# A change to a kernel

A Trainium2 kernel in raw Bass. Each change is traced through the code before it is run; then its result is given, and at the end why.

## The inputs

The reference program's inputs, by name, type and shape:

~~~text
x: float32 [50000, 160]
src: int32 [50000]
dst: int32 [50000]
edge_attr_10: float32 [50000, 10]
edge_attr_4: float32 [50000, 4]
edge_attr_8: float32 [50000, 8]
node_vec1: float32 [50000, 1]
L0_gnn_W1_s: float32 [64, 64]
L0_gnn_W1_v: float32 [32, 32]
L0_gnn_fc_w1: float32 [8, 64]
L0_gnn_fc_b1: float32 [64]
L0_gnn_fc_w2: float32 [64, 192]
L0_gnn_fc_b2: float32 [192]
L0_gnn_W2_s: float32 [96, 96]
L0_gnn_W2_v: float32 [96, 32]
L0_gnn_Wsc_s: float32 [64, 96]
L0_gnn_Wsc_v: float32 [32, 32]
L1_gnn_W_si0: float32 [64, 64]
L1_gnn_W_si1: float32 [32, 32]
L1_gnn_W_l1_0: float32 [64, 64]
L1_gnn_W_l1_1: float32 [32, 32]
L1_gnn_W_l2_00: float32 [64, 64]
L1_gnn_W_l2_10: float32 [32, 64]
L1_gnn_W_l2_01: float32 [64, 32]
L1_gnn_W_l2_11: float32 [32, 32]
L1_gnn_W_fc1: float32 [10, 100]
L1_gnn_W_fc2: float32 [100, 192]
~~~

## The kernel

This version passes the check below. Parts that the changes do not touch are left out, as marked.

~~~python
from contextlib import ExitStack
import numpy as np
import concourse.bass as bass
from concourse import mybir
F32 = mybir.dt.float32
I32 = mybir.dt.int32
ALU = mybir.AluOpType
ACT = mybir.ActivationFunctionType
AX = mybir.AxisListType
N = 50000
E = 50000
P = 128
MUL0, MUL1 = 64, 32
VEC = 3 * MUL1
D = MUL0 + VEC
DA = D + 1
SW = MUL0 + MUL1
WN = 2 * MUL0 + 2 * MUL1
NT = 100
TILES = N // NT
PAIR = 2
NB = TILES // PAIR
RING = 6
ROW = 392
EP = P * ROW
CHUNKS = EP // P
REC = 6
LISTED = 512
TC = LISTED // P
EPS = 1e-5
AHEAD, BEHIND = 2, 7
PEEL = 8
LOOPS = (NB - AHEAD - PEEL) // RING
LAST = PEEL + LOOPS * RING
class Turn:
    def __init__(self, n, m, uses, slot, half, tiles, serial):
        self.n, self.m, self.uses, self.slot, self.half, self.tiles, self.serial = n, m, uses, slot, half, tiles, serial
    def freed(self, depth):
        return self.n if self.serial else self.n - depth + 1
    def freed_m(self, depth):
        return self.m if self.serial else self.m - depth + 1
def main_turn(b, i=None):
    if i is None:
        if not 0 <= b < NB:
            return None
        return Turn(b, b, b // RING, b % RING, b % 2, PAIR, False)
    return Turn(i * RING + b, i * RING + b, i + b // RING, b % RING, b % 2, PAIR, False)
def run_steps(eng, step, ahead_of=None):
    for s in range(PEEL):
        step(lambda k: main_turn(s - k))
    with eng.Fori(0, LOOPS) as i:
        if ahead_of:
            ahead_of(i)
        for j in range(RING):
            step(lambda k: main_turn(PEEL + j - k, i))
    for s in range(LAST, NB + BEHIND + 1):
        step(lambda k: main_turn(s - k))
def hold(eng, sem, count):
    if isinstance(count, int) and count <= 0:
        return
    eng.wait_ge(sem, count)
def wait_apart(eng, sem, count, passed):
    if isinstance(count, int) and count <= 0:
        return
    eng.wait_ge(sem, count)
    eng.sem_inc(passed, 1)
def build(nc, x, xg_rows, sd, dst_rows, dst_next, row_last, sh, ee, wts, out):
    xmid = nc.dram_tensor("xmid", [N, DA], F32, kind="Internal").ap()
    sources = nc.dram_tensor("sources", [N, D], F32, kind="Internal").ap()
    start_tab = nc.dram_tensor("start_tab", [1, LISTED], I32, kind="Internal").ap()
    edge_rec = nc.dram_tensor("edge_rec", [EP, REC], I32, kind="Internal").ap()
    long_tab = nc.dram_tensor("long_tab", [LISTED, 4], I32, kind="Internal").ap()
    long_num = nc.dram_tensor("long_num", [1, 1], I32, kind="Internal").ap()
    with ExitStack() as ctx:
        def sb(name, shape, dt=F32):
            return ctx.enter_context(nc.sbuf_tensor(name, shape, dt))
        def ps(name, shape, dt=F32):
            return ctx.enter_context(nc.psum_tensor(name, shape, dt))
        def sem(name):
            return ctx.enter_context(nc.semaphore(name))
        ident = sb("ident", [P, P])
        iota_n = sb("iota_n", [P, NT])
        neghalf = sb("neghalf", [P, 2 * PAIR])
        zeros = sb("zeros", [P, 4 * P])
        w = {name: sb("w_" + name, list(ap.shape)) for name, ap in wts.items()}
        S1 = RING + 1
        win = sb("win", [P, S1, PAIR, REC], I32)
        starts = sb("starts", [1, LISTED], I32)
        ee_sb = sb("ee_sb", [16, S1, PAIR, P])
# ... lines 90 to 102 left out
        h2 = sb("h2", [NT, PAIR, D])
        hT2 = sb("hT2", [SW, PAIR, 2, NT])
        ev = sb("ev", [NT, S1, PAIR, 2, D])
        he = sb("he", [P, 2, PAIR, D])
        hn = sb("hn", [P, 2, PAIR, DA])
        she = sb("she", [P, S1, PAIR, 4])
        hT = sb("hT", [SW, S1, PAIR, 4, P])
        hid = sb("hid", [P, 2, PAIR, P])
        xw_sb = sb("xw_sb", [P, 2, PAIR, D + WN])
        xs0 = sb("xs0", [P, 2, PAIR, D])
        pw = sb("pw", [P, PAIR, MUL0])
        qv = sb("qv", [P, PAIR, 3, MUL1])
        tv = sb("tv", [P, 2, PAIR, MUL1])
        msg = sb("msg", [P, 2, PAIR, 4, SW])
        drel = sb("drel", [P, PAIR])
        base = sb("base", [P, PAIR])
        base_i = sb("base_i", [P, 1], I32)
        sel = sb("sel", [P, 2, PAIR, NT])
        aggT = sb("aggT", [SW, 2, PAIR, 4, NT])
        fe = sb("fe", [P, 2, PAIR, 2 * SW + 1])
        hT_ps = ps("hT_ps", [P, PAIR, 4, P])
        hT2_ps = ps("hT2_ps", [P, 512])
        xw_ps = ps("xw_ps", [P, PAIR, 512])
        agg_ps = ps("agg_ps", [P, PAIR, 512])
        out_ps = ps("out_ps", [P, 512])
        setup(nc, ctx, sb, sem, dict(locals()))
        for layer, (node_rows, edge_rows, new_dram) in enumerate([(x, xg_rows, xmid), (xmid, sources, out)]):
            one_layer(nc, ctx, layer, node_rows, edge_rows, new_dram, dict(locals()))
def setup(nc, ctx, sb, sem, v):
    w, wts = v["w"], v["wts"]
    ident, iota_n, neghalf, zeros = v["ident"], v["iota_n"], v["neghalf"], v["zeros"]
    xn, hn, fe, ee_sb, hid = v["xn"], v["hn"], v["fe"], v["ee_sb"], v["hid"]
    dst_rows, dst_next, row_last, sd = v["dst_rows"], v["dst_next"], v["row_last"], v["sd"]
    start_tab, long_tab, long_num = v["start_tab"], v["long_tab"], v["long_num"]
    sh, edge_rec, starts = v["sh"], v["edge_rec"], v["starts"]
    agg_ps = v["agg_ps"]
# ... lines 139 to 187 left out
    with nc.Block() as block:
# ... lines 189 to 210 left out
        def _(pool):
# ... lines 212 to 226 left out
            for k in range(2 * TC):
                pool.indirect_dma_start(out=found_i[:, k, :], out_offset=None, in_=dst_rows,
                                        in_offset=bass.IndirectOffsetOnAxis(ap=full_i[:, k:k + 1], axis=0)).then_inc(s_found, 16)
            pool.wait_ge(s_rec, 1)
            pool.wait_ge(s_list, 16 * (3 + TC))
            for k in range(TC):
                pool.indirect_dma_start(out=long_tab, out_offset=bass.IndirectOffsetOnAxis(ap=pos_i[:, k:k + 1], axis=0),
                                        in_=rec_i[:, k, :], in_offset=None,
                                        bounds_check=LISTED - 1, oob_is_err=False).then_inc(s_scat, 16)
        @block.vector
        def _(dve):
            count = [0]
            def link(ins):
                count[0] += 1
                ins.then_inc(s_vec, 1)
                dve.wait_ge(s_vec, count[0])
# ... lines 243 to 261 left out
            dve.tensor_copy(recs[:, :, 0:2], raw_sd[:, :, :])
            dve.tensor_copy(recs[:, :, 2:REC].bitcast(F32), raw_sh[:, :, :]).then_inc(s_recs, 1)
            dve.wait_ge(s_w, 16 * nw)
            r8, r32, r3 = 1 / np.sqrt(64.0), 1 / np.sqrt(32.0), 1 / np.sqrt(3.0)
            agg0 = 1 / np.sqrt(96.0) / np.sqrt(E / 2 / N)
            agg1 = 0.25 * 0.5 / np.sqrt(96.0)
            for name, scale in (("lin_s0", r8), ("lin_v0", r32), ("sc_s0", r8), ("sc_v0", r32), ("out_s0", agg0), ("out_v0", agg0),
                                ("pre_s", r8), ("pre_v", r32), ("out_s1", agg1), ("out_v1", agg1),
                                ("fc1_1", 1 / np.sqrt(10.0))):
                dve.tensor_scalar(w[name][:, :], w[name][:, :], float(scale), None, ALU.mult)
            for name, scale in (("fc2_0", 1.0), ("fc2_1", np.sqrt(2.0) / np.sqrt(100.0))):
                a = WN - MUL1
                dve.tensor_scalar(w[name][:, 0:a], w[name][:, 0:a], float(scale), None, ALU.mult)
                dve.tensor_scalar(w[name][:, a:WN], w[name][:, a:WN], float(scale * r3), None, ALU.mult)
            dve.wait_ge(s_found, 16 * 2 * TC)
            for k in range(2 * TC):
# ... lines 278 to 311 left out
        def _(pe):
            pe.wait_ge(s_vec, 3)
            pe.matmul(agg_ps[:, 0, 0:1], ones[:, :], bad[:, :], start=True, stop=True).then_inc(s_cnt, 1)
            pe.wait_ge(s_cnt, 2)
            pe.matmul(agg_ps[:, 1, 0:TC], upper[:, :], flag[:, :], start=True, stop=True)
            pe.matmul(agg_ps[:, 1, P:P + TC], ones[:, :], flag[:, :], start=True, stop=True).then_inc(s_pref, 1)
def one_layer(nc, ctx, layer, node_rows, edge_rows, new_dram, v):
    w = {k[:-1]: t for k, t in v["w"].items() if k.endswith(str(layer))}
    ident, iota_n, neghalf, zeros = v["ident"], v["iota_n"], v["neghalf"], v["zeros"]
    win, starts, ee_sb, xg, xn, xo = v["win"], v["starts"], v["ee_sb"], v["xg"], v["xn"], v["xo"]
    st, mv, ve, rs, nmr, he, hn, she = v["st"], v["mv"], v["ve"], v["rs"], v["nmr"], v["he"], v["hn"], v["she"]
    hT, hid, xw_sb, xs0, pw, qv, tv, msg = v["hT"], v["hid"], v["xw_sb"], v["xs0"], v["pw"], v["qv"], v["tv"], v["msg"]
    drel, base, base_i, sel, aggT, fe = v["drel"], v["base"], v["base_i"], v["sel"], v["aggT"], v["fe"]
    st2, mv2, ve2, rs2, nmr2, h2, hT2, ev = (v[k] for k in ("st2", "mv2", "ve2", "rs2", "nmr2", "h2", "hT2", "ev"))
    hT_ps, hT2_ps, xw_ps, agg_ps, out_ps = v["hT_ps"], v["hT2_ps"], v["xw_ps"], v["agg_ps"], v["out_ps"]
    sources = v["sources"]
    xw = D + WN
    pre_ps = hT_ps[:, :, :, :].rearrange("p j c e -> p j (c e)")[:, :, 0:2 * D].rearrange("p j (k c) -> p j k c", k=2)
    edge_rec, long_tab, long_num, ee = v["edge_rec"], v["long_tab"], v["long_num"], v["ee"][layer]
    first = layer == 0
    nfeat = ee.shape[0]
    krad = nfeat + (1 if first else 0)
    hidden = 64 if first else 100
    khid = hidden + (1 if first else 0)
    S1 = RING + 1
    outw = SW if first else MUL0
    def sem(name):
        return ctx.enter_context(nc.semaphore(f"{name}{layer}"))
    def sem_first(name):
        return sem(name) if first else None
    win_in = [sem(f"win_in{k}_") for k in range(S1)]
    ee_in = [sem(f"ee_in{k}_") for k in range(S1)]
    xn_in = [sem(f"xn_in{k}_") for k in range(S1)]
# ... lines 345 to 367 left out
    hT_copied = sem_first("hT_copied")
# ... lines 369 to 371 left out
    xw_copied = sem("xw_copied")
# ... lines 373 to 390 left out
    def harmonics(t):
        return she[:, t.slot, 0:t.tiles, :] if first else win[:, t.slot, 0:t.tiles, 2:REC].bitcast(F32)
# ... lines 393 to 405 left out
    with nc.Block() as block:
        @block.sync
        def _(sp):
            def load_tile(t, j, start):
                sp.dma_start(win[:, t.slot, j, :], edge_rec[bass.ds(start, P), :]).then_inc(win_in[t.slot], 16)
                sp.dma_start(ee_sb[0:nfeat, t.slot, j, :], ee[:, bass.ds(start, P)]).then_inc(ee_in[t.slot], 16)
            cols = new_dram.shape[1]
            def rows_of(dram, t):
                return dram[bass.ds(t.n * (PAIR * NT), PAIR * NT), :].rearrange("(j p) c -> p j c", p=NT)
            def load_waits(t):
                hold(sp, sel_ready, t.freed(RING))
                if first:
                    hold(sp, she_ready, t.freed(RING))
                    hold(sp, xo_ready, t.freed(RING))
                else:
                    hold(sp, msg_ready, t.freed(RING))
                hold(sp, hid_done, t.freed(RING))
            def step(T):
                t = T(-2)
                if t:
                    if isinstance(t.n, int):
                        first_edge = [sp.value_load(starts[:, t.n * PAIR + j:t.n * PAIR + j + 1], min_val=0, max_val=EP - P)
                                      for j in range(PAIR)]
                    else:
                        first_edge = group[t.slot]
                    load_waits(t)
                    for j in range(PAIR):
                        load_tile(t, j, first_edge[j])
                    if first:
                        sp.dma_start(xn[0:NT, t.slot, :, :], rows_of(node_rows, t)).then_inc(xn_in[t.slot], 16)
                if (t := T(1)) and not first:
                    hold(sp, stored[t.slot], t.uses * per_store)
                    sp.dma_start(xo[0:NT, t.slot, :, :], rows_of(node_rows, t)).then_inc(xn_in[t.slot], 16)
                t = T(7 if first else 6)
                if t:
                    sp.wait_ge(base_rows_ready if first else rows_ready, t.m + 1)
                    sp.dma_start(rows_of(new_dram, t), xo[0:NT, t.slot, :, 0:cols]).then_inc(stored[t.slot], 16)
                    if first:
                        sp.dma_start(rows_of(sources, t), ev[:, t.slot, :, 0, :]).then_inc(stored[t.slot], 16)
            group = {}
            regs = [sp.alloc_register(f"first_edge{layer}_{k}") for k in range(RING * PAIR)]
            def load_group(i):
                at = (PEEL + AHEAD) * PAIR
                sp.load(regs, starts[:, bass.ds(i * (RING * PAIR) + at, RING * PAIR)])
                for k in range(RING):
                    group[(PEEL + AHEAD + k) % RING] = [sp.snap(regs[k * PAIR + j], min_val=0, max_val=EP - P) for j in range(PAIR)]
# ... lines 452 to 457 left out
            def load(f):
                tile = sp.value_load(long_tab[bass.ds(f, 1), 0:1], min_val=0, max_val=TILES - 1)
                start = sp.value_load(long_tab[bass.ds(f, 1), 1:2], min_val=0, max_val=EP - P)
                sp.reg_mov(edge, start)
                sp.wait_ge(sel_ready, NB)
                hold(sp, drel_ready, NB)
                sp.dma_start(base_i[:, :], long_tab[bass.ds(f, 1), 3:4].partition_broadcast(P)).then_inc(base_in, 16)
                return tile, start
            def chunk(t, record, j):
                tile, start = record
                sp.wait_ge(agg_done, t.n)
                load_waits(t)
                load_tile(t, 0, sp.snap(edge, min_val=0, max_val=EP - P))
                sp.reg_add(edge, edge, P)
                dst = xn if first else xo
                sp.dma_start(dst[0:NT, t.slot, 0, :], node_rows[bass.ds(tile * NT, NT), :]).then_inc(xn_in[t.slot], 16)
            def finish(t, record, f):
                sp.wait_ge(base_rows_ready if first else rows_ready, t.m + 1)
                sp.dma_start(new_dram[bass.ds(record[0] * NT, NT), :], xo[0:NT, t.slot, 0, 0:cols]).then_inc(stored[RING], 16)
                if first:
                    sp.dma_start(sources[bass.ds(record[0] * NT, NT), :], ev[:, t.slot, 0, 0, :]).then_inc(stored[RING], 16)
                wait_apart(sp, stored[RING], f * per_store + per_store, passed)
            second_pass(sp, load, chunk, finish)
        @block.gpsimd
        def _(pool):
            def gather(t):
                wait_apart(pool, win_in[t.slot], (t.uses + 1) * (16 * t.tiles), passed)
                wait_apart(pool, he_ready if first else msg_ready, t.freed(RING), passed)
                for j in range(t.tiles):
                    pool.indirect_dma_start(out=xg[:, t.slot, j, :], out_offset=None, in_=edge_rows,
                                            in_offset=bass.IndirectOffsetOnAxis(ap=win[:, t.slot, j, 0:1], axis=0)
                                            ).then_inc(xg_in[t.slot], 16)
            def rstd(t):
                b = t.tiles
                hold(pool, hn_ready, t.freed(2))
                hold(pool, she_ready, t.freed(2))
                wait_apart(pool, mv_ready, t.n + 1, passed)
                pool.tensor_scalar(ve[:, :, 0:b], mv[:, t.half, :, 0:b, 1], EPS, None, ALU.add).then_inc(ve_ready, 1)
                pool.wait_ge(ve_ready, t.n + 1)
                pool.tensor_tensor(rs[:, t.half, :, 0:b], ve[:, :, 0:b],
                                   neghalf[:, 0:2 * b].rearrange("p (a b) -> p a b", a=2), ALU.pow).then_inc(rs_ready, 1)
            def rstd2(t):
                b = t.tiles
                hold(pool, h2_ready, t.freed_m(1))
                wait_apart(pool, mv2_ready, t.m + 1, passed)
                pool.tensor_scalar(ve2[:, 0:b], mv2[:, 0:b, 1], EPS, None, ALU.add).then_inc(ve2_ready, 1)
                pool.wait_ge(ve2_ready, t.m + 1)
                pool.tensor_tensor(rs2[:, 0:b], ve2[:, 0:b], neghalf[0:NT, 0:b], ALU.pow).then_inc(rs2_ready, 1)
            def residual(t):
                b = t.tiles
                if not t.serial:
                    hold(pool, stored[t.slot], t.uses * per_store)
                wait_apart(pool, hn_ready, t.n + 1, passed)
                o, a, h = xo[:, t.slot, 0:b, :], xn[:, t.slot, 0:b, :], hn[:, t.half, 0:b, :]
                pool.tensor_tensor(o, a, h, ALU.add).then_inc(xo_ready, 1)
            def step(T):
                if (t := T(6)) and first:
                    rstd2(t)
                if t := T(-1):
                    gather(t)
                if (t := T(2)) and first:
                    residual(t)
                if (t := T(0)) and first:
                    rstd(t)
            step(lambda k: main_turn(-1 - k))
            run_steps(pool, step)
            def chunk(t, record, j):
                gather(t)
                if first:
                    rstd(t)
                    residual(t)
            second_pass(pool, lambda f: None, chunk, lambda t, r, f: rstd2(t) if first else None)
        @block.vector
        def _(dve):
# ... lines 532 to 551 left out
            def scales(t):
                b = t.tiles
                dve.wait_ge(rs_ready, t.n + 1)
                hold(dve, hn_ready, t.freed(2))
                dve.scalar_tensor_tensor(out=nmr[:, t.half, 0:b], in0=mv[:, t.half, 1, 0:b, 0], scalar=-1.0,
                                         in1=rs[:, t.half, 1, 0:b], op0=ALU.mult, op1=ALU.mult).then_inc(nmr_ready, 1)
                r = rs[:, t.half, 0, 0:b]
                hold(dve, xs0_ready, t.freed(RING))
                dve.tensor_tensor(she[:, t.slot, 0:b, :], win[:, t.slot, 0:b, 2:REC].bitcast(F32), r.unsqueeze(2).to_broadcast([P, b, 4]),
                                  ALU.mult).then_inc(she_ready, 1)
            def one_hot(t):
                b = t.tiles
                dve.wait_ge(win_in[t.slot], (t.uses + 1) * (16 * b))
                dve.wait_ge(base_set, t.m + 2 if t.serial else t.n + 1)
                dve.tensor_tensor(drel[:, 0:b], win[:, t.slot, 0:b, 1], base[:, 0:b], ALU.subtract).then_inc(drel_ready, 1)
                dve.wait_ge(drel_ready, t.n + 1)
                if not t.serial:
                    dve.tensor_scalar(base[:, :], base[:, :], float(PAIR * NT), None, ALU.add).then_inc(base_set, 1)
                hold(dve, agg_done, t.freed(2))
                for j in range(b):
                    ins = dve.tensor_scalar(sel[:, t.half, j, :], iota_n[:, :], drel[:, j:j + 1], None, ALU.is_equal)
                ins.then_inc(sel_ready, 1)
            def messages(t):
# ... lines 575 to 577 left out
                x_v = xs[:, :, MUL0:D].rearrange("p j (c m) -> p j c m", c=3)
                dve.wait_ge(xw_copied, t.n + 1)
                if first:
                    dve.wait_ge(she_ready, t.n + 1)
# ... lines 582 to 586 left out
                e1 = harmonics(t)[:, :, 1:4].unsqueeze(3)
                dve.tensor_tensor(pw[:, 0:b, :], x_s, wt[:, :, MUL0:2 * MUL0], ALU.mult).then_inc(pw_ready, 1)
                dve.tensor_tensor(qv[:, 0:b, :, :], x_v, e1.to_broadcast([P, b, 3, MUL1]), ALU.mult).then_inc(qv_ready, 1)
                hold(dve, agg_done, t.freed(2))
                dve.wait_ge(pw_ready, t.n + 1)
# ... lines 592 to 604 left out
            def new_rows(t):
                b = t.tiles
                if first:
# ... lines 608 to 610 left out
                    dve.tensor_tensor(g[:, :, SW:2 * SW].rearrange("p j (c m) -> p j c m", c=3),
                                      o[:, :, SW:2 * SW].rearrange("p j (c m) -> p j c m", c=3),
                                      g[:, :, 0:MUL1].unsqueeze(2).to_broadcast([NT, b, 3, MUL1]), ALU.mult).then_inc(gated_ready, 1)
                    dve.wait_ge(gated_ready, t.m + 1)
                    dve.wait_ge(xo_ready, t.n + 1)
# ... lines 616 to 625 left out
            def stats2(t):
                b = t.tiles
                dve.wait_ge(rows_ready, t.m + 1)
                for j in range(b):
                    ins = dve.bn_stats(st2[:, j, :], xo[0:NT, t.slot, j, 0:D])
                ins.then_inc(raw_stats2, 1)
                hold(dve, rs2_ready, t.freed_m(1))
                wait_apart(dve, raw_stats2, t.m + 1, passed)
                for j in range(b):
                    ins = dve.bn_aggr(mv2[:, j, :], st2[:, j, :])
                ins.then_inc(mv2_ready, 1)
            def scales2(t):
                b = t.tiles
                dve.wait_ge(rs2_ready, t.m + 1)
                hold(dve, h2_ready, t.freed_m(1))
                dve.scalar_tensor_tensor(out=nmr2[:, 0:b], in0=mv2[:, 0:b, 0], scalar=-1.0,
                                         in1=rs2[:, 0:b], op0=ALU.mult, op1=ALU.mult).then_inc(nmr2_ready, 1)
            def base_rows(t):
                b = t.tiles
                dve.wait_ge(ev_ready, t.m + 1)
                o = xo[0:NT, t.slot, 0:b, 0:D]
                dve.tensor_tensor(o, o, ev[:, t.slot, 0:b, 1, :], ALU.add).then_inc(base_rows_ready, 1)
            dve.memset(base[:, 0:1], 0.0)
            dve.memset(base[:, 1:2], float(NT)).then_inc(base_set, 1)
            def step(T):
                if t := T(6):
                    new_rows(t)
                    if first:
                        stats2(t)
                if t := T(3):
                    messages(t)
                if (t := T(1)) and first:
                    scales(t)
                if (t := T(6)) and first:
                    scales2(t)
                if t := T(3):
                    one_hot(t)
                if (t := T(0)) and first:
                    stats(t)
                if (t := T(7)) and first:
                    base_rows(t)
            run_steps(dve, step)
            def load(f):
                dve.wait_ge(base_in, f * 16 + 16)
                dve.tensor_copy(base[:, 0:1], base_i[:, :]).then_inc(base_set, 1)
            def chunk(t, record, j):
                if first:
                    stats(t)
                one_hot(t)
                if first:
                    scales(t)
                messages(t)
            def finish(t, record, f):
                new_rows(t)
                if first:
                    stats2(t)
                    scales2(t)
                    base_rows(t)
            second_pass(dve, load, chunk, finish)
        @block.scalar
        def _(act):
            def hidden_act(t):
                b = t.tiles
                act.wait_ge(hid_done, t.n + 1)
                hold(act, xw_done, t.freed(2))
                act.activation(hid[0:hidden, t.half, 0:b, :], xw_ps[0:hidden, 0:b, xw:xw + P],
                               ACT.Silu if first else ACT.Relu).then_inc(hid_ready, 1)
            def node_h(t):
                act.wait_ge(nmr_ready, t.n + 1)
                hold(act, hT_done, t.freed(2))
                hold(act, xo_ready, t.freed(2))
                for j in range(t.tiles):
                    ins = act.activation(hn[:, t.half, j, 0:D], xn[:, t.slot, j, 0:D], ACT.Relu, bias=nmr[:, t.half, j:j + 1],
                                         scale=rs[:, t.half, 1, j:j + 1])
                ins.then_inc(hn_ready, 1)
            def copy_hT(t):
                b = t.tiles
                act.wait_ge(hT_done, t.n + 1)
                hold(act, out_done, t.freed_m(RING))
                hold(act, xw_done, t.freed(RING))
                act.copy(hT[:, t.slot, 0:b, :, :], hT_ps[0:SW, 0:b, :, :]).then_inc(hT_copied, 1)
            def copy_xw(t):
                b = t.tiles
                act.wait_ge(xw_done, t.n + 1)
                hold(act, msg_ready, t.freed(2))
                c = 0 if first else D
                act.copy(xw_sb[:, t.half, 0:b, c:xw], xw_ps[:, 0:b, c:xw]).then_inc(xw_copied, 1)
                if first:
                    act.wait_ge(xw_copied, t.n + 1)
                    act.wait_ge(she_ready, t.n + 1)
                else:
                    act.wait_ge(xg_in[t.slot], (t.uses + 1) * (16 * b))
                    act.wait_ge(win_in[t.slot], (t.uses + 1) * (16 * b))
                for j in range(b):
                    xs = xw_sb[:, t.half, j, 0:D] if first else xg[:, t.slot, j, :]
                    ins = act.activation(xs0[:, t.half, j, :], xs, ACT.Copy, scale=harmonics(t)[:, j, 0:1])
                ins.then_inc(xs0_ready, 1)
            def copy_agg(t):
                b = t.tiles
                if t.serial:
                    act.wait_ge(agg_closed, t.m - (NB - 1))
                else:
                    act.wait_ge(agg_done, t.n + 1)
                hold(act, out_done, t.freed_m(2))
                act.copy(aggT[:, t.half, 0:b, :, :], agg_ps[0:SW, 0:b, 0:4 * NT].rearrange("p j (c n) -> p j c n", c=4)
                         ).then_inc(aggT_copied, 1)
            def gates(t):
                if not first:
                    return
                b = t.tiles
                act.wait_ge(out_done, t.m + 1)
                hold(act, rows_ready, t.freed_m(2))
                act.activation(fe[0:NT, t.half, 0:b, 0:SW], out_ps[0:NT, 0:b * 2 * SW].rearrange("p (j c) -> p j c", j=b)[:, :, 0:SW],
                               ACT.Silu).then_inc(gates_ready, 1)
            def node_h2(t):
                act.wait_ge(nmr2_ready, t.m + 1)
                hold(act, hT2_done, t.freed_m(1))
                for j in range(t.tiles):
                    ins = act.activation(h2[:, j, :], xo[0:NT, t.slot, j, 0:D], ACT.Relu, bias=nmr2[:, j:j + 1], scale=rs2[:, j:j + 1])
                ins.then_inc(h2_ready, 1)
            def copy_hT2(t):
                b = t.tiles
                act.wait_ge(hT2_done, t.m + 1)
                hold(act, pre_done, t.freed_m(1))
                act.copy(hT2[:, 0:b, :, :], hT2_ps[0:SW, 0:b * 2 * NT].rearrange("p (j c n) -> p j c n", j=b, c=2)
                         ).then_inc(hT2_copied, 1)
            def scale_pre(t):
                act.wait_ge(pre_done, t.m + 1)
                for j in range(t.tiles):
                    ins = act.activation(ev[:, t.slot, j, :, :], pre_ps[0:NT, j, :, :], ACT.Copy, scale=xo[0:NT, t.slot, j, D:DA])
                ins.then_inc(ev_ready, 1)
            def step(T):
                if (t := T(2)) and first:
                    copy_hT(t)
                if (t := T(7)) and first:
                    copy_hT2(t)
                if t := T(4):
                    copy_agg(t)
                if t := T(5):
                    gates(t)
                if (t := T(6)) and first:
                    node_h2(t)
                if (t := T(1)) and first:
                    node_h(t)
                if (t := T(7)) and first:
                    scale_pre(t)
                if t := T(2):
                    copy_xw(t)
                if t := T(1):
                    hidden_act(t)
            run_steps(act, step)
            def chunk(t, record, j):
                hidden_act(t)
                if first:
                    node_h(t)
                    copy_hT(t)
                copy_xw(t)
            def finish(t, record, f):
                copy_agg(t)
                gates(t)
                if first:
                    node_h2(t)
                    copy_hT2(t)
                    scale_pre(t)
            second_pass(act, lambda f: None, chunk, finish)
        @block.tensor
        def _(pe):
            def transposes(t):
                hold(pe, hT_copied, t.freed(1))
                hold(pe, ev_ready, t.m if t.serial else t.n - 6 + 1)
                pe.wait_ge(he_ready, t.n + 1)
                for j in range(t.tiles):
                    pe.transpose(hT_ps[0:SW, j, 0, :], he[:, t.half, j, 0:SW], ident[:, :])
                    pe.transpose(hT_ps[0:SW, j, 1, :], he[:, t.half, j, MUL0:D], ident[:, :])
                pe.wait_ge(hn_ready, t.n + 1)
                for j in range(t.tiles):
                    pe.transpose(hT_ps[0:SW, j, 2, :], hn[:, t.half, j, 0:SW], ident[:, :])
                    ins = pe.transpose(hT_ps[0:SW, j, 3, :], hn[:, t.half, j, MUL0:D], ident[:, :])
                ins.then_inc(hT_done, 1)
            def radial(t):
                pe.wait_ge(ee_in[t.slot], (t.uses + 1) * (16 * t.tiles))
                hold(pe, xw_copied, t.freed(1))
                hold(pe, hid_ready, t.freed(1))
                for j in range(t.tiles):
                    ins = pe.matmul(xw_ps[0:hidden, j, xw:xw + P], w["fc1_"][:, :], ee_sb[0:krad, t.slot, j, :],
                                    start=True, stop=True)
                ins.then_inc(hid_done, 1)
            def edges(t):
                if first:
                    pe.wait_ge(hT_copied, t.n + 1)
                pe.wait_ge(hid_ready, t.n + 1)
                hold(pe, xw_copied, t.freed(1))
                for j in range(t.tiles):
                    if first:
                        pe.matmul(xw_ps[:, j, 0:MUL0], hT[0:MUL0, t.slot, j, 0, :], w["lin_s"][:, :], start=True, stop=True)
                        pe.matmul(xw_ps[:, j, MUL0:D], hT[:, t.slot, j, 1, :], w["lin_v"][:, :], start=True, stop=True)
                    ins = pe.matmul(xw_ps[:, j, D:D + WN], hid[0:khid, t.half, j, :], w["fc2_"][:, :], start=True, stop=True)
                ins.then_inc(xw_done, 1)
            def sums(t):
                pe.wait_ge(msg_ready, t.n + 1)
                pe.wait_ge(sel_ready, t.n + 1)
                if not t.serial:
                    hold(pe, aggT_copied, t.freed_m(1))
                for j in range(t.tiles):
                    for c in range(4):
                        ins = pe.matmul(agg_ps[0:SW, j, c * NT:(c + 1) * NT], msg[:, t.half, j, c, :], sel[:, t.half, j, :],
                                        start=not t.serial, stop=not t.serial, skip_group_check=t.serial)
                ins.then_inc(agg_done, 1)
            def outputs(t):
                pe.wait_ge(aggT_copied, t.m + 1)
                hold(pe, rows_ready, t.freed_m(1))
                for j in range(t.tiles):
                    o = j * 2 * SW
                    if first:
                        pe.matmul(out_ps[0:NT, o:o + outw], hT[0:MUL0, t.slot, j, 2, 0:NT], w["sc_s"][:, :], start=True, stop=True)
                    pe.matmul(out_ps[0:NT, o:o + outw], aggT[:, t.half, j, 0, :], w["out_s"][:, :],
                              start=not first, stop=True, skip_group_check=first)
                    if first:
                        pe.matmul(out_ps[0:NT, o + outw:o + outw + VEC], hT[:, t.slot, j, 3, 0:NT], w["sc_v"][:, :],
                                  start=False, stop=True, skip_group_check=True)
                    for c in range(3):
                        ins = pe.matmul(out_ps[0:NT, o + outw + c * MUL1:o + outw + (c + 1) * MUL1], aggT[:, t.half, j, 1 + c, :],
                                        w["out_v"][:, :], start=False, stop=True, skip_group_check=True)
                ins.then_inc(out_done, 1)
            def transposes2(t):
                pe.wait_ge(h2_ready, t.m + 1)
                hold(pe, hT2_copied, t.freed_m(1))
                for j in range(t.tiles):
                    for c in range(2):
                        o = (2 * j + c) * NT
                        ins = pe.transpose(hT2_ps[0:SW, o:o + NT], h2[:, j, c * MUL0:c * MUL0 + SW], ident[0:NT, 0:NT])
                ins.then_inc(hT2_done, 1)
            def pre(t):
                pe.wait_ge(hT2_copied, t.m + 1)
                if t.serial:
                    pe.wait_ge(hT_copied, t.n + 1)
                else:
                    hold(pe, hT_copied, min(t.n + 6, NB) if isinstance(t.n, int) else t.n + 6)
                for j in range(t.tiles):
                    pe.matmul(pre_ps[0:NT, j, :, 0:MUL0], hT2[0:MUL0, j, 0, :], pre_w["s"][:, :], start=True, stop=True)
                    ins = pe.matmul(pre_ps[0:NT, j, :, MUL0:D], hT2[:, j, 1, :], pre_w["v"][:, :], start=True, stop=True)
                ins.then_inc(pre_done, 1)
            pre_w = {k: v["w"]["pre_" + k] for k in "sv"}
            def step(T):
                if t := T(4):
                    sums(t)
                if t := T(5):
                    outputs(t)
                if (t := T(7)) and first:
                    pre(t)
                if t := T(2):
                    edges(t)
                if (t := T(6)) and first:
                    transposes2(t)
                if t := T(1):
                    if first:
                        transposes(t)
                    radial(t)
            run_steps(pe, step)
            def load(f):
                pe.wait_ge(aggT_copied, f + NB)
                pe.matmul(agg_ps[0:SW, 0, 0:4 * NT], zeros[:, 0:SW], zeros[:, 0:4 * NT], start=True, stop=False, skip_group_check=True)
            def chunk(t, record, j):
                radial(t)
                if first:
                    transposes(t)
                edges(t)
                sums(t)
            def finish(t, record, f):
                pe.matmul(agg_ps[0:SW, 0, 0:4 * NT], zeros[:, 0:SW], zeros[:, 0:4 * NT], start=False, stop=True,
                          skip_group_check=True).then_inc(agg_closed, 1)
                outputs(t)
                if first:
                    transposes2(t)
                    pre(t)
            second_pass(pe, load, chunk, finish)
def kernel(**inputs):
    import concourse.bacc as bacc
    from concourse.bass_utils import run_bass_kernel_spmd
    a = {k: np.ascontiguousarray(v) for k, v in inputs.items()}
    arrays = {}
    def rows(v):
        return v.reshape(-1, MUL1, 3).transpose(0, 2, 1).reshape(-1, VEC)
# ... lines 909 to 926 left out
    arrays["sh"] = sh
    for layer, name in enumerate(("edge_attr_8", "edge_attr_10")):
        t = np.zeros((a[name].shape[1], EP), np.float32)
        t[:, :E] = a[name].T
        arrays[f"ee{layer}"] = t
    def three(m):
        t = np.zeros((VEC, VEC), np.float32)
        for c in range(3):
            t[c * MUL1:(c + 1) * MUL1, c * MUL1:(c + 1) * MUL1] = m
        return t
    def gates_first(m):
        return np.concatenate([m[:, MUL0:SW], m[:, :MUL0]], axis=1)
    g0 = {k[7:]: v for k, v in a.items() if k.startswith("L0_gnn_")}
    g1 = {k[7:]: v for k, v in a.items() if k.startswith("L1_gnn_")}
    weights = {
        "fc1_0": np.concatenate([g0["fc_w1"], g0["fc_b1"][None]], axis=0),
        "fc2_0": np.concatenate([g0["fc_w2"], g0["fc_b2"][None]], axis=0),
        "lin_s0": g0["W1_s"], "lin_v0": three(g0["W1_v"]),
        "sc_s0": gates_first(g0["Wsc_s"]), "sc_v0": three(g0["Wsc_v"]),
        "out_s0": gates_first(g0["W2_s"]), "out_v0": g0["W2_v"],
        "fc1_1": g1["W_fc1"], "fc2_1": g1["W_fc2"],
        "pre_s": np.concatenate([g1["W_l1_0"], g1["W_si0"]], axis=1),
        "pre_v": np.concatenate([three(g1["W_l1_1"]), three(g1["W_si1"])], axis=1),
        "out_s1": np.concatenate([g1["W_l2_00"], g1["W_l2_10"]], axis=0),
        "out_v1": np.concatenate([g1["W_l2_01"], g1["W_l2_11"]], axis=0),
    }
    arrays.update(weights)
    arrays = {"in_" + k: np.ascontiguousarray(v) for k, v in arrays.items()}
    nc = bacc.Bacc("TRN2", target_bir_lowering=False, num_devices=1)
    ap = {k[3:]: nc.dram_tensor(k, v.shape, mybir.dt.from_np(v.dtype), kind="ExternalInput").ap() for k, v in arrays.items()}
    out = nc.dram_tensor("out", (N, D), F32, kind="ExternalOutput").ap()
    build(nc, ap["x"], ap["xg_rows"], ap["sd"], ap["dst_rows"], ap["dst_next"], ap["row_last"], ap["sh"], [ap["ee0"], ap["ee1"]],
          {k: ap[k] for k in weights}, out)
    r = run_bass_kernel_spmd(nc, [arrays], core_ids=[0])
    got = np.asarray(r.results[0]["out"])
    res = np.zeros((N, D), np.float32)
    res[:, :MUL0] = got[:, :MUL0]
    res[:, MUL0:] = got[:, MUL0:].reshape(N, 3, MUL1).transpose(0, 2, 1).reshape(N, VEC)
    return res
~~~

## The check

Each version is built for the chip and then run in the instruction-level simulator with its race detector on. The run must end, and the outputs must be finite and agree with the reference within bounds. A version can fail by a data race, a semaphore race, a deadlock, NaN or inf, wrong values, a read of memory that it has not written, or a refusal by the build. The simulator fills memory that was never written with NaN and refuses most reads of bytes that still belong to an earlier tile.

## Change 1, to the kernel above

~~~diff
--- before.py
+++ after.py
@@ -15,6 +15,7 @@
 D = MUL0 + VEC
 DA = D + 1
 SW = MUL0 + MUL1
+BLOCKS = 4 * SW // P
 WN = 2 * MUL0 + 2 * MUL1
 NT = 100
 TILES = N // NT
@@ -55,6 +56,10 @@
             step(lambda k: main_turn(PEEL + j - k, i))
     for s in range(LAST, NB + BEHIND + 1):
         step(lambda k: main_turn(s - k))
+def out_cols(outw):
+    def col(feature):
+        return 0 if feature < SW else outw + (feature // SW - 1) * MUL1
+    return [(col(k * P), col((k + 1) * P - 1) + MUL1) for k in range(BLOCKS)]
 def hold(eng, sem, count):
     if isinstance(count, int) and count <= 0:
         return
@@ -118,7 +123,7 @@
         base = sb("base", [P, PAIR])
         base_i = sb("base_i", [P, 1], I32)
         sel = sb("sel", [P, 2, PAIR, NT])
-        aggT = sb("aggT", [SW, 2, PAIR, 4, NT])
+        aggT = sb("aggT", [P, 2, PAIR, BLOCKS, NT])
         fe = sb("fe", [P, 2, PAIR, 2 * SW + 1])
         hT_ps = ps("hT_ps", [P, PAIR, 4, P])
         hT2_ps = ps("hT2_ps", [P, 512])
@@ -265,8 +270,8 @@
             r8, r32, r3 = 1 / np.sqrt(64.0), 1 / np.sqrt(32.0), 1 / np.sqrt(3.0)
             agg0 = 1 / np.sqrt(96.0) / np.sqrt(E / 2 / N)
             agg1 = 0.25 * 0.5 / np.sqrt(96.0)
-            for name, scale in (("lin_s0", r8), ("lin_v0", r32), ("sc_s0", r8), ("sc_v0", r32), ("out_s0", agg0), ("out_v0", agg0),
-                                ("pre_s", r8), ("pre_v", r32), ("out_s1", agg1), ("out_v1", agg1),
+            for name, scale in (("lin_s0", r8), ("lin_v0", r32), ("sc_s0", r8), ("sc_v0", r32), *((f"out{k}_0", agg0) for k in range(BLOCKS)),
+                                ("pre_s", r8), ("pre_v", r32), *((f"out{k}_1", agg1) for k in range(BLOCKS)),
                                 ("fc1_1", 1 / np.sqrt(10.0))):
                 dve.tensor_scalar(w[name][:, :], w[name][:, :], float(scale), None, ALU.mult)
             for name, scale in (("fc2_0", 1.0), ("fc2_1", np.sqrt(2.0) / np.sqrt(100.0))):
@@ -316,6 +321,7 @@
             pe.matmul(agg_ps[:, 1, 0:TC], upper[:, :], flag[:, :], start=True, stop=True)
             pe.matmul(agg_ps[:, 1, P:P + TC], ones[:, :], flag[:, :], start=True, stop=True).then_inc(s_pref, 1)
 def one_layer(nc, ctx, layer, node_rows, edge_rows, new_dram, v):
+    first = layer == 0
     w = {k[:-1]: t for k, t in v["w"].items() if k.endswith(str(layer))}
     ident, iota_n, neghalf, zeros = v["ident"], v["iota_n"], v["neghalf"], v["zeros"]
     win, starts, ee_sb, xg, xn, xo = v["win"], v["starts"], v["ee_sb"], v["xg"], v["xn"], v["xo"]
@@ -327,8 +333,8 @@
     sources = v["sources"]
     xw = D + WN
     pre_ps = hT_ps[:, :, :, :].rearrange("p j c e -> p j (c e)")[:, :, 0:2 * D].rearrange("p j (k c) -> p j k c", k=2)
+    hid_ps = xw_ps[:, :, xw:xw + P] if first else hT_ps[:, :, 0, :]
     edge_rec, long_tab, long_num, ee = v["edge_rec"], v["long_tab"], v["long_num"], v["ee"][layer]
-    first = layer == 0
     nfeat = ee.shape[0]
     krad = nfeat + (1 if first else 0)
     hidden = 64 if first else 100
@@ -688,7 +694,7 @@
                 b = t.tiles
                 act.wait_ge(hid_done, t.n + 1)
                 hold(act, xw_done, t.freed(2))
-                act.activation(hid[0:hidden, t.half, 0:b, :], xw_ps[0:hidden, 0:b, xw:xw + P],
+                act.activation(hid[0:hidden, t.half, 0:b, :], hid_ps[0:hidden, 0:b, :],
                                ACT.Silu if first else ACT.Relu).then_inc(hid_ready, 1)
             def node_h(t):
                 act.wait_ge(nmr_ready, t.n + 1)
@@ -703,7 +709,9 @@
                 act.wait_ge(hT_done, t.n + 1)
                 hold(act, out_done, t.freed_m(RING))
                 hold(act, xw_done, t.freed(RING))
-                act.copy(hT[:, t.slot, 0:b, :, :], hT_ps[0:SW, 0:b, :, :]).then_inc(hT_copied, 1)
+                w_ = 3 * P + NT
+                act.copy(hT[:, t.slot, 0:b, :, :].rearrange("p j k e -> p j (k e)")[:, :, 0:w_],
+                         hT_ps[0:SW, 0:b, :, :].rearrange("p j k e -> p j (k e)")[:, :, 0:w_]).then_inc(hT_copied, 1)
             def copy_xw(t):
                 b = t.tiles
                 act.wait_ge(xw_done, t.n + 1)
@@ -727,7 +735,7 @@
                 else:
                     act.wait_ge(agg_done, t.n + 1)
                 hold(act, out_done, t.freed_m(2))
-                act.copy(aggT[:, t.half, 0:b, :, :], agg_ps[0:SW, 0:b, 0:4 * NT].rearrange("p j (c n) -> p j c n", c=4)
+                act.copy(aggT[:, t.half, 0:b, :, :], agg_ps[:, 0:b, 0:BLOCKS * NT].rearrange("p j (k n) -> p j k n", k=BLOCKS)
                          ).then_inc(aggT_copied, 1)
             def gates(t):
                 if not first:
@@ -799,15 +807,16 @@
                     pe.transpose(hT_ps[0:SW, j, 1, :], he[:, t.half, j, MUL0:D], ident[:, :])
                 pe.wait_ge(hn_ready, t.n + 1)
                 for j in range(t.tiles):
-                    pe.transpose(hT_ps[0:SW, j, 2, :], hn[:, t.half, j, 0:SW], ident[:, :])
-                    ins = pe.transpose(hT_ps[0:SW, j, 3, :], hn[:, t.half, j, MUL0:D], ident[:, :])
+                    pe.transpose(hT_ps[0:SW, j, 2, 0:NT], hn[0:NT, t.half, j, 0:SW], ident[0:NT, 0:NT])
+                    ins = pe.transpose(hT_ps[0:SW, j, 3, 0:NT], hn[0:NT, t.half, j, MUL0:D], ident[0:NT, 0:NT])
                 ins.then_inc(hT_done, 1)
             def radial(t):
                 pe.wait_ge(ee_in[t.slot], (t.uses + 1) * (16 * t.tiles))
-                hold(pe, xw_copied, t.freed(1))
+                if first:
+                    hold(pe, xw_copied, t.freed(1))
                 hold(pe, hid_ready, t.freed(1))
                 for j in range(t.tiles):
-                    ins = pe.matmul(xw_ps[0:hidden, j, xw:xw + P], w["fc1_"][:, :], ee_sb[0:krad, t.slot, j, :],
+                    ins = pe.matmul(hid_ps[0:hidden, j, :], w["fc1_"][:, :], ee_sb[0:krad, t.slot, j, :],
                                     start=True, stop=True)
                 ins.then_inc(hid_done, 1)
             def edges(t):
@@ -822,13 +831,14 @@
                     ins = pe.matmul(xw_ps[:, j, D:D + WN], hid[0:khid, t.half, j, :], w["fc2_"][:, :], start=True, stop=True)
                 ins.then_inc(xw_done, 1)
             def sums(t):
+                flat = msg[:, :, :, :, :].rearrange("p h j c m -> p h j (c m)")
                 pe.wait_ge(msg_ready, t.n + 1)
                 pe.wait_ge(sel_ready, t.n + 1)
                 if not t.serial:
                     hold(pe, aggT_copied, t.freed_m(1))
                 for j in range(t.tiles):
-                    for c in range(4):
-                        ins = pe.matmul(agg_ps[0:SW, j, c * NT:(c + 1) * NT], msg[:, t.half, j, c, :], sel[:, t.half, j, :],
+                    for k in range(BLOCKS):
+                        ins = pe.matmul(agg_ps[:, j, k * NT:(k + 1) * NT], flat[:, t.half, j, k * P:(k + 1) * P], sel[:, t.half, j, :],
                                         start=not t.serial, stop=not t.serial, skip_group_check=t.serial)
                 ins.then_inc(agg_done, 1)
             def outputs(t):
@@ -836,16 +846,16 @@
                 hold(pe, rows_ready, t.freed_m(1))
                 for j in range(t.tiles):
                     o = j * 2 * SW
+                    fresh = True
                     if first:
-                        pe.matmul(out_ps[0:NT, o:o + outw], hT[0:MUL0, t.slot, j, 2, 0:NT], w["sc_s"][:, :], start=True, stop=True)
-                    pe.matmul(out_ps[0:NT, o:o + outw], aggT[:, t.half, j, 0, :], w["out_s"][:, :],
-                              start=not first, stop=True, skip_group_check=first)
-                    if first:
-                        pe.matmul(out_ps[0:NT, o + outw:o + outw + VEC], hT[:, t.slot, j, 3, 0:NT], w["sc_v"][:, :],
+                        pe.matmul(out_ps[0:NT, o:o + SW], hT[0:MUL0, t.slot, j, 2, 0:NT], w["sc_s"][:, :], start=True, stop=True)
+                        pe.matmul(out_ps[0:NT, o + SW:o + 2 * SW], hT[:, t.slot, j, 3, 0:NT], w["sc_v"][:, :],
                                   start=False, stop=True, skip_group_check=True)
-                    for c in range(3):
-                        ins = pe.matmul(out_ps[0:NT, o + outw + c * MUL1:o + outw + (c + 1) * MUL1], aggT[:, t.half, j, 1 + c, :],
-                                        w["out_v"][:, :], start=False, stop=True, skip_group_check=True)
+                        fresh = False
+                    for k, (c0, c1) in enumerate(out_cols(outw)):
+                        ins = pe.matmul(out_ps[0:NT, o + c0:o + c1], aggT[:, t.half, j, k, :], w[f"out{k}_"][:, :],
+                                        start=fresh, stop=True, skip_group_check=not fresh)
+                        fresh = False
                 ins.then_inc(out_done, 1)
             def transposes2(t):
                 pe.wait_ge(h2_ready, t.m + 1)
@@ -884,7 +894,7 @@
             run_steps(pe, step)
             def load(f):
                 pe.wait_ge(aggT_copied, f + NB)
-                pe.matmul(agg_ps[0:SW, 0, 0:4 * NT], zeros[:, 0:SW], zeros[:, 0:4 * NT], start=True, stop=False, skip_group_check=True)
+                pe.matmul(agg_ps[:, 0, 0:BLOCKS * NT], zeros[:, 0:P], zeros[:, 0:BLOCKS * NT], start=True, stop=False, skip_group_check=True)
             def chunk(t, record, j):
                 radial(t)
                 if first:
@@ -892,7 +902,7 @@
                 edges(t)
                 sums(t)
             def finish(t, record, f):
-                pe.matmul(agg_ps[0:SW, 0, 0:4 * NT], zeros[:, 0:SW], zeros[:, 0:4 * NT], start=False, stop=True,
+                pe.matmul(agg_ps[:, 0, 0:BLOCKS * NT], zeros[:, 0:P], zeros[:, 0:BLOCKS * NT], start=False, stop=True,
                           skip_group_check=True).then_inc(agg_closed, 1)
                 outputs(t)
                 if first:
@@ -934,6 +944,13 @@
         for c in range(3):
             t[c * MUL1:(c + 1) * MUL1, c * MUL1:(c + 1) * MUL1] = m
         return t
+    def out_blocks(layer, scalars, vectors):
+        outw = scalars.shape[1]
+        t = np.zeros((4 * SW, outw + VEC), np.float32)
+        t[:SW, :outw] = scalars
+        for c in range(3):
+            t[(c + 1) * SW:(c + 2) * SW, outw + c * MUL1:outw + (c + 1) * MUL1] = vectors
+        return {f"out{k}_{layer}": t[k * P:(k + 1) * P, c0:c1] for k, (c0, c1) in enumerate(out_cols(outw))}
     def gates_first(m):
         return np.concatenate([m[:, MUL0:SW], m[:, :MUL0]], axis=1)
     g0 = {k[7:]: v for k, v in a.items() if k.startswith("L0_gnn_")}
@@ -943,12 +960,12 @@
         "fc2_0": np.concatenate([g0["fc_w2"], g0["fc_b2"][None]], axis=0),
         "lin_s0": g0["W1_s"], "lin_v0": three(g0["W1_v"]),
         "sc_s0": gates_first(g0["Wsc_s"]), "sc_v0": three(g0["Wsc_v"]),
-        "out_s0": gates_first(g0["W2_s"]), "out_v0": g0["W2_v"],
+        **out_blocks(0, gates_first(g0["W2_s"]), g0["W2_v"]),
         "fc1_1": g1["W_fc1"], "fc2_1": g1["W_fc2"],
         "pre_s": np.concatenate([g1["W_l1_0"], g1["W_si0"]], axis=1),
         "pre_v": np.concatenate([three(g1["W_l1_1"]), three(g1["W_si1"])], axis=1),
-        "out_s1": np.concatenate([g1["W_l2_00"], g1["W_l2_10"]], axis=0),
-        "out_v1": np.concatenate([g1["W_l2_01"], g1["W_l2_11"]], axis=0),
+        **out_blocks(1, np.concatenate([g1["W_l2_00"], g1["W_l2_10"]], axis=0),
+                     np.concatenate([g1["W_l2_01"], g1["W_l2_11"]], axis=0)),
     }
     arrays.update(weights)
     arrays = {"in_" + k: np.ascontiguousarray(v) for k, v in arrays.items()}
~~~

### Trace

1. Hunks in order.
- `BLOCKS = 4 * SW // P` = 384 // 128 = 3.
- `out_cols(outw)` gives a column range of `out_ps` per 128-feature block.
- `aggT` goes from `[SW, 2, PAIR, 4, NT]` to `[P, 2, PAIR, 3, NT]`.
- The setup scale list names `out{k}_0` and `out{k}_1`.
- `first` moves up; `hid_ps` is the `xw_ps` tail in layer 0 and `hT_ps[:, :, 0, :]` in layer 1.
- `hidden_act` and `radial` use `hid_ps`; `radial` loses the `xw_copied` hold in layer 1.
- `copy_hT` copies 484 flat columns per tile instead of 512.
- `copy_agg`, `sums`, `load`, `finish` use 128 partitions and 300 columns of `agg_ps`.
- `transposes` narrows the hn transposes to NT rows and NT output columns.
- `outputs` runs three matmuls of 128 contraction rows.
- The host builds `out_blocks`.

2. `out_cols` by hand. For outw = 96, k=0: col(0)=0; col(127)=96+0, plus 32 gives (0,128). k=1: col(128)=96; col(255)=96+32, plus 32 gives (96,160). k=2: col(256)=128; col(383)=160, plus 32 gives (128,192). For outw = 64: (0,96), (64,128), (96,160). Are the nonzero weights all inside? Rows 0..127 hold the scalars and rows 0..31 of component 1, in columns 0..outw+31. Rows 128..255 hold components 1 and 2, rows 256..383 components 2 and 3. Every nonzero lies inside its slice.

3. Names. `w = {k[:-1]: ...}` turns `out1_0` into `out1_` for layer 0 and `out0_1` into `out0_` for layer 1; `endswith(str(layer))` tests the last digit only. `w[f"out{k}_"]` finds each one. The widths are 128, 64, 64 in layer 0 and 96, 64, 64 in layer 1, with 128 rows. All six are scaled in setup by the same agg0 or agg1 as before. The loading loop is left out; `w` is built from `wts`, and the printed names agree.

4. `sums`. `flat[:, half, j, k*128:(k+1)*128]` flattens four adjacent rows of 96, so feature c*96+m is row c*96+m of `out_blocks`. The output is `[128, 100]` at columns 0, 100, 200: 1200 bytes, one bank per j. With `start=True` for each k, the bank's bits are cleared but not its data, and the column sets are disjoint. In the serial pass `load` writes zeros over columns 0:300 on all 128 partitions with `start=True`; later matmuls find the bits set and add. `zeros` has 512 columns. `copy_agg` reads exactly these 300 columns, behind `agg_done` or `agg_closed`. This closes.

5. `outputs` bits in layer 1. For j=0, k=0 starts and writes 0:96; k=1 writes 64:128, adding on 64:96 and overwriting on 96:128, whose bits were cleared; k=2 adds on 96:128 and overwrites 128:160. j=1 begins at 192 with `start=True`; j=0 is complete and its data stay. The Trainium skill's PSUM page says `first_mm` clears bits over the bank, not data. In layer 0, `sc_s` starts on 0:96 and `sc_v` overwrites 96:192, after which three blocks add. `aggT` is guarded by `aggT_copied` and the hold on `out_done`. Values are right.

6. Layer 1 `hid_ps`. Who else touches `hT_ps` in layer 1? `transposes`, `copy_hT`, `pre` and `scale_pre` all run only under `first`. Tile n: `radial` holds `hid_ready >= n`, so `hidden_act(n-1)` has finished reading; `hidden_act(n)` waits `hid_done >= n+1`. Does the removed `xw_copied` hold protect anything else? `edges` keeps its own `hold(pe, xw_copied, t.freed(1))` ahead of the write to `xw_ps`. `hid` halves are guarded by `xw_done`, and `ee_sb` slots by `hid_done`. For n=0, 1, 250 and 499 the same pairs hold. No race or cycle follows.

7. Narrowed transposes. The input `hn[0:100, ..., 96]` with `ident[0:100, 0:100]` gives `[96, 100]`, legal shapes. Flat columns of `hT_ps` per j, partitions 0..95: chunk 0 is 0..127, chunk 1 is 128..255, chunk 2 is 256..355, chunk 3 is 384..483. So 356..383 and 484..511 are no longer written here.

8. Does `copy_hT` avoid both gaps? `w_ = 3 * P + NT` = 484, so it reads flat 0..483. The tail 484..511 is avoided, but 356..383 lies inside the read: 28 columns by 96 partitions, in both banks.

9. Does anything else write 356..383? `pre_ps` spans `0:2 * D` = 0:320 per j, stopping short. `hid_ps` touches chunk 0 only, and later. Setup's PE block is printed in full and writes only `agg_ps`. No printed Vector or Scalar instruction writes `hT_ps`. Setup's printed unpacking names `agg_ps` and no `hT_ps`; parts of its body are left out, and the diff adds nothing there. `start=True` elsewhere clears bits, not data. On the printed lines these bytes are never written.

10. Is the gap consumed later? `outputs` reads `hT[..., 2, 0:NT]` and `hT[..., 3, 0:NT]`; `edges` reads chunks 0 and 1. Columns 100..127 of chunk 2 in `hT` are dead, so the final values are untouched. The Scalar copy itself still reads PSUM that holds the never-written fill, NaN. Before the change the transposes wrote all 128 columns of chunks 2 and 3, so the full copy was covered.

11. When is it met? `copy_hT` of tile 0 runs at step 2 of layer 0, after `hT_done >= 1`, on every schedule. It is the first `copy_hT` in the kernel.

12. Weighing. The block arithmetic, weights, flags, semaphores and bank sharing close. The remaining fault is the first `copy_hT`, a certain read of never-written PSUM columns 356..383. A check on reads refuses it. The same fill seen as NaN on the way is the second reading, and a pass is possible if the check looks only at consumed values or a left-out setup line fills the bank. The forecast is a read of unwritten memory.

Verdict before the run: it reads memory that it has not written, or goes out of bounds (chance of passing: 36 in 100).

### Result

The version read memory that it had not written, or went out of bounds.

~~~text
RuntimeError: Attempt to read data for psum tensor hT_ps (id: 1) accessed memory that's partially uninitialized
~~~

## Trying a fix

Steps 7 to 9 found it: the tensor `hT_ps` in the message is the source of `copy_hT`, and "partially uninitialized" fits columns 356..383. The repair must read only written columns; splitting the copy does that and keeps the narrowed transposes.

~~~diff
--- before.py
+++ after.py
@@ -710,7 +710,6 @@
                 hold(act, out_done, t.freed_m(RING))
                 hold(act, xw_done, t.freed(RING))
-                w_ = 3 * P + NT
-                act.copy(hT[:, t.slot, 0:b, :, :].rearrange("p j k e -> p j (k e)")[:, :, 0:w_],
-                         hT_ps[0:SW, 0:b, :, :].rearrange("p j k e -> p j (k e)")[:, :, 0:w_]).then_inc(hT_copied, 1)
+                act.copy(hT[:, t.slot, 0:b, 0:2, :], hT_ps[0:SW, 0:b, 0:2, :])
+                act.copy(hT[:, t.slot, 0:b, 2:4, 0:NT], hT_ps[0:SW, 0:b, 2:4, 0:NT]).then_inc(hT_copied, 1)
             def copy_xw(t):
                 b = t.tiles
~~~

The first copy takes both full he chunks, the second only the NT columns that the hn transposes write, so neither reads a gap. `edges` and `outputs` read nothing else of `hT`. `hT_copied` still rises once per tile, on the later of two copies on one in-order queue, as `node_h` does. The remaining risk is a fault hidden behind the first: the strided four-dimensional pattern, or the mixed add and overwrite in layer 1. Chance of passing: 86 in 100.

The patched version passed the check.

The run confirms the cause and the cure: the split copy reads only written columns, so the read is gone rather than hidden, and the narrowed transposes stay. The patched version was not run on a chip. The feared second fault did not show. The patch gives up the single copy, so `copy_hT` now issues two Scalar instructions per turn, with the increment on the second; `hT_copied` thus rises once per turn, which in the main pass is two tiles, and not once per tile. No other printed place needs the same mending.

## Why change 1 failed

The deciding rule, that a read of unwritten PSUM is refused, comes from the message. Before the change, transposes that filled all 128 columns of each chunk protected the full copy.

On a chip (not run) no checker would refuse the read: the 28 columns land in `hT` chunk 2, columns 100..127, which no printed line reads. The PSUM page of the Trainium skill says such memory reads as 0.0 or as leftover data.

The trace in hindsight. Steps 7 to 9 decided it, and step 10 rightly found the bytes dead.

Step 6 goes beyond the printed code, though it is not shown wrong, where it says "For n=0, 1, 250 and 499 the same pairs hold": `NB = TILES // PAIR` is 250, so the main turns end at 249. Index 250 and above can only be serial chunks, whose numbering sits in the left-out `second_pass`.

The result settles step 12's two doubts: the check objects to the copy itself, not only to consumed values, and no left-out setup line had filled those columns. Step 3 rested on the left-out weight loading. The block and weight changes stand in the patched version, which passed.

To carry over. When producers into a shared PSUM tile are narrowed but keep their old offsets, list the written column ranges and compare them with every read across them; trimming the tail leaves inner gaps.
